# A change to a kernel

A Trainium2 kernel in raw Bass. Each change is traced through the code before it is run; then its result is given, and at the end why.

## The inputs

From the reference program:

~~~python
kernel_name = 'mk_vit_tower_d1_tok_img768_r4_37714f'
~~~

The reference program's inputs, by name, type and shape:

~~~text
x: float32 [64, 3, 112, 112]
L0_tok_ln1_g: float32 [3840]
L0_tok_ln1_b: float32 [3840]
L0_tok_w1: float32 [3840, 192]
L0_tok_b1: float32 [192]
L0_tok_ln2_g: float32 [960]
L0_tok_ln2_b: float32 [960]
L0_tok_w2: float32 [960, 192]
L0_tok_b2: float32 [192]
L0_attn_ln_g: float32 [192]
L0_attn_ln_b: float32 [192]
L0_attn_qw: float32 [192, 192]
L0_attn_qb: float32 [192]
L0_attn_kw: float32 [192, 192]
L0_attn_kb: float32 [192]
L0_attn_vw: float32 [192, 192]
L0_attn_vb: float32 [192]
L0_attn_inw: float32 [576, 192]
L0_attn_inb: float32 [576]
L0_attn_mow: float32 [192, 192]
L0_attn_mob: float32 [192]
L0_attn_ow: float32 [192, 192]
L0_attn_ob: float32 [192]
L0_ffn_norm1_w: float32 [192]
L0_ffn_norm1_b: float32 [192]
L0_ffn_qkv_w: float32 [576, 192]
L0_ffn_qkv_b: float32 [576]
L0_ffn_proj_w: float32 [192, 192]
L0_ffn_proj_b: float32 [192]
L0_ffn_norm2_w: float32 [192]
L0_ffn_norm2_b: float32 [192]
L0_ffn_w_gate: float32 [192, 8]
L0_ffn_W1: float32 [8, 192, 768]
L0_ffn_b1: float32 [8, 768]
L0_ffn_W2: float32 [8, 768, 192]
L0_ffn_b2: float32 [8, 192]
~~~

## The kernel

This version passes the check below. Parts that the changes do not touch are left out, as marked.

~~~python
from contextlib import ExitStack
import concourse.bass as bass
from concourse import mybir
F32 = mybir.dt.float32
BF16 = mybir.dt.bfloat16
I32 = mybir.dt.int32
U32 = mybir.dt.uint32
ALU = mybir.AluOpType
ACT = mybir.ActivationFunctionType
X = mybir.AxisListType.X
P = 128
B = 64
G = 7
T = G * G
D = 192
H2 = D // 2
# ... lines 17 to 20 left out
KC = CELL * CELL * CH // P
PATCH = 5 * CELL * CELL * CH
WAVE = PATCH // 4
NA = 7 * B
NB = 6 * B
# ... lines 26 to 29 left out
FRONT = 3
AH = 12
AHD = D // AH
NP = B // 2
E = 8
HID = 768
HC = HID // P
# ... lines 37 to 42 stand in the diff
UNIT_AT = [(1, 2, 16), (2, 1, 16), (3, 0, 32)]
C_ID = 0
C_MK = C_ID + P
# ... lines 46 to 49 left out
C_EPS = C_NH + 2
C_EI = C_EPS + 2
C_VAL = C_EI + E
C_ER = C_VAL + 2
# ... lines 54 to 60 stand in the diff
            if not full and not 0 <= t - lag < n:
                return None
            return (t - lag, (u - lag) % unroll, k + (u - lag) // unroll)
        return item
    first = -(-(depth - 1) // unroll)
    last = n // unroll
    for t in range(first * unroll):
        slot(at(t, t // unroll, t % unroll, False))
    with eng.Fori(first, last) as k:
        for u in range(unroll):
            slot(at(unroll * k + u, k, u, True))
    for t in range(last * unroll, n + depth - 1):
        slot(at(t, t // unroll, t % unroll, False))
class Windows:
    def __init__(self, nc, ctx, sb, sem, A, const, ones, xnT, wqkv, colg, mowT, owT, hall, base_d, h2_d, pe1, pt1, pp, s):
        self.nc, self.const, self.xnT, self.wqkv, self.colg, self.mowT, self.owT = nc, const, xnT, wqkv, colg, mowT, owT
        self.hall, self.base_d, self.h2_d, self.pe1, self.pt1, self.pp, self.s = hall, base_d, h2_d, pe1, pt1, pp, s
        own = ExitStack()
        self.stg = sb("stg", [H2 + 1, 2, 2, 3, P], to=own)
        self.qkv = sb("qkv", [P, 2, 3, 3 * D], to=own)
        self.prod = sb("prod", [P, 3, 3, D], to=own)
        self.sc = sb("sc", [P, 3, 3, WH], to=own)
        self.ex = sb("ex", [P, 3, 3, WH], to=own)
        self.mx = sb("mx", [P, 3, WH], to=own)
        self.ob = sb("ob", [P, 3, D], to=own)
        self.oT = sb("oT", [H2, 2, 3 * P], to=own)
        self.gall = sb("gall", [H2, 2, POS, B], to=own)
        self.g12 = sb("g12", [H2, 2, 15, B], to=own)
        self.accT = sb("accT", [H2, 2, 2 * TT, B], to=own)
        self.st3 = sb("st3", [H2 + 1, 2, 2, P], to=own)
        own.close()
        self.stg_set, self.stg_used, self.qkv_mm, self.qkv_out, self.qkv_free = sem("stg_set"), sem("stg_used"), sem("qkv_mm"), sem("qkv_out"), sem("qkv_free")
        self.w_sc, self.w_ex, self.w_o, self.o_T, self.o_out = sem("w_sc"), sem("w_ex"), sem("w_o"), sem("o_T"), sem("o_out")
        self.so_mm, self.so_out, self.pooled, self.gelu_set, self.acc_set = sem("so_mm"), sem("so_out"), sem("pooled"), sem("gelu_set"), sem("acc_set")
        self.st3_set, self.st3_used, self.mix_mm, self.h2_set = sem("st3_set"), sem("st3_used"), sem("mix_mm"), sem("h2_set")
    def gpsimd(self, pool):
# ... lines 97 to 99 left out
        def slot(item):
            if (it := item(0)):
                i, u, _ = it
                pool.wait_ge(self.stg_used, i + 1)
                for h in range(2):
                    src = xnT[:, h, bass.ds(FRONT + 6 * i, 6), :].rearrange("p (w s) b -> p s w b", s=3)
# ... lines 106 to 108 left out
        def mix(item):
            i, u, _ = item(0)
# ... lines 111 to 114 left out
    def tensor(self, pe):
        nc, mm = self.nc, self.nc.tensor.matmul
        pe1, pt1, pp, stg = self.pe1, self.pt1, self.pp, self.stg
        ident = self.const[:, C_ID:C_ID + P]
# ... lines 119 to 129 left out
        def slot(item):
            a, c = item(0), item(2)
            if c:
                i, u, _ = c
# ... lines 134 to 139 left out
            if a:
                i, u, _ = a
                pe.wait_ge(self.stg_set, i + 1)
                qkv(i, u, 0)
            if c:
                i, u, _ = c
# ... lines 146 to 151 left out
            if a:
                i, u, _ = a
# ... lines 154 to 157 left out
        def mix(item):
            i, u, _ = item(0)
# ... lines 160 to 165 left out
    def scalar(self, act):
        nc = self.nc
        pe1, pt1, pp, gall, colg = self.pe1, self.pt1, self.pp, self.gall, self.colg
# ... lines 169 to 174 left out
        def slot(item):
            a, b, c = item(0), item(1), item(2)
            if c:
                i, u, _ = c
# ... lines 179 to 182 left out
            if c:
                i, u, _ = c
                act.wait_ge(self.so_mm, i + 1)
                for m in range(2):
                    dst = gall[:, m, bass.ds(6 * i, 6), :].rearrange("p (w s) b -> p s w b", s=3)
# ... lines 188 to 192 left out
            if b:
                i, u, _ = b
# ... lines 195 to 202 left out
    def vector(self, dve):
        nc, v, xnT, qkv, prod = self.nc, self.nc.vector, self.xnT, self.qkv, self.prod
        dve.wait_ge(self.s["xh_out"], 25)
        for src, dst, n in ((FRONT, FRONT + 48, 15), (FRONT + 48, FRONT + 63, 3)):
# ... lines 207 to 219 left out
        def slot(item):
            if not (it := item(1)):
                return
            i, u, _ = it
# ... lines 224 to 228 left out
            sc, ex, mx = self.sc, self.ex, self.mx
# ... lines 230 to 266 left out
        def mix(item):
            i, u, _ = item(0)
            dve.wait_ge(self.mix_mm, i + 1)
            row = self.hall[:, bass.ds(i, 1), :].rearrange("p o d -> p (o d)")
            v.tensor_tensor(row, row, self.pp[:, u, 0:D], ALU.add).then_inc(self.h2_set, 1)
        run_slots(dve, TT, 1, mix)
    def sync(self, sp, bs_st, last):
        for n in range(4):
            sp.wait_ge(bs_st[n], 112)
        sp.dma_start(self.hall[:, 0:TT], self.base_d.rearrange("(i t) b d -> (t b) i d", t=2)).then_inc(self.s["base_ld"], 16)
        for g in range(5):
            sp.wait_ge(self.h2_set, 5 * g + 5)
            for q in range(2):
                dst = self.h2_d.rearrange("b (i t) d -> t b i d", t=2)[q, :, 5 * g:5 * g + 5, :]
# ... lines 281 to 296 stand in the diff
        self.st = sb("st", [P, 32], to=own)
        self.bn = sb("bn", [P, 2, 6], to=own)
        self.xh2 = sb("xh2", [P, D], to=own)
# ... lines 300 to 302 left out
        self.vbd = sb("vbd", [P, 2, 6, 2 * (AHD + 1)], to=own)
        self.pm = sb("pm", [P, AH, B], to=own)
        self.mx2 = sb("mx2", [P, AH], to=own)
# ... lines 306 to 313 stand in the diff
        self.i8 = sb("i8", [P, E], U32, to=own)
        self.idx = sb("idx", [P, 2], to=own)
# ... lines 316 to 363 stand in the diff
                g.tensor_tensor(st[:, 2:3], st[:, 1:2], eps, ALU.add)
                pool.drain()
                g.tensor_tensor(st[:, 2:3], st[:, 2:3], mhalf, ALU.pow)
# ... lines 367 to 373 left out
                g.tensor_tensor(st[:, 3:4], st[:, 3:4], mhalf, ALU.pow).then_inc(self.a_r, 1)
            if c:
                i = c[0]
                pool.wait_ge(self.c_var, i + 1)
                g.tensor_tensor(st[:, 8:9], st[:, 7:8], eps, ALU.add)
                pool.drain()
                g.tensor_tensor(st[:, 8:9], st[:, 8:9], mhalf, ALU.pow).then_inc(self.c_r, 1)
# ... lines 381 to 410 stand in the diff
        dve.wait_ge(self.s["h2_st"], 160)
        dve.drain()
        v.memset(self.pm[:], 0.0)
        v.memset(self.vbd[:], 0.0)
        dve.drain()
        v.memset(self.vbd[0:T, :, :, AHD:AHD + 1], 1.0)
        v.memset(self.vbd[B:B + T, :, :, 2 * AHD + 1:2 * AHD + 2], 1.0)
        v.memset(self.acc[:], 0.0)
# ... lines 419 to 429 stand in the diff
            return t[:, bass.ds(i, 1), :].rearrange("p o d -> p (o d)")
        def stats(src, k, bnk):
            v.bn_stats(self.bn[:, bnk], src)
# ... lines 433 to 451 stand in the diff
                    for h in range(2):
# ... lines 453 to 504 stand in the diff
                dve.drain()
                v.tensor_tensor(t[:, 1:3], self.oh[:], t[:, 0:1].to_broadcast([P, 2, E]), ALU.mult)
# ... lines 507 to 525 stand in the diff
        dve.drain()
        v.tensor_scalar(cnt256, cnt, 1 / ROWS, None, ALU.mult)
        dve.drain()
# ... lines 529 to 538 left out
        dve.drain()
        v.tensor_tensor(ge, js.unsqueeze(2).to_broadcast([P, NT, E]), cum.unsqueeze(1).to_broadcast([P, NT, E]), ALU.is_ge)
        dve.drain()
# ... lines 542 to 613 stand in the diff
                    last = f(self.xT2[0:H2, h], pt1[0:H2, 0, h * P:(h + 1) * P], ACT.Identity, bias=colg[:, h, 4:5], scale=colg[:, h, 3:4])
                last.then_inc(self.a_xT, 1)
            if n1 is not None:
                act.wait_ge(self.b_pv, n1)
                for m in range(2):
                    for e in range(2):
                        src = pp[m * B:m * B + T, 0, 256:256 + D].rearrange("p (h e d) -> p h e d", e=2, d=AHD)[:, :, e]
                        last = f(self.vbd[e * B:e * B + T, m, :, e * (AHD + 1):e * (AHD + 1) + AHD], src, ACT.Copy)
                last.then_inc(self.a_v, 1)
# ... lines 623 to 629 stand in the diff
            i, u, h = b
            act.wait_ge(self.e_T, i + 1)
            f(self.xsT[:].rearrange("p h n -> p (h n)"), pt1[0:H2, 0, :], ACT.Copy).then_inc(self.e_xT, 1)
        def hidden(item):
# ... lines 634 to 636 left out
            act.wait_ge(self.y_free, i + 1)
# ... lines 638 to 643 left out
            act.drain().then_inc(self.e_free, 1)
# ... lines 645 to 648 left out
    def tensor(self, pe):
        nc, mm, T_, pe1, pt1, pp = self.nc, self.nc.tensor.matmul, self.nc.tensor.transpose, self.pe1, self.pt1, self.pp
        ident, const = self.const[:, C_ID:C_ID + P], self.const
# ... lines 652 to 658 stand in the diff
                pe.wait_ge(self.b_on, n2)
                for m in range(2):
                    for h in range(2):
# ... lines 662 to 673 stand in the diff
                pe.wait_ge(self.a_k, n1)
                for g in range(2):
                    for m in range(2):
                        for h in range(2):
                            rows = H2 + h
                            mm(pp[0:H2, g, m * P:(m + 1) * P], self.wqk[0:rows, h, g * D + m * H2:g * D + (m + 1) * H2],
                               self.xT2[0:rows, h], start=(h == 0), stop=(h == 1))
# ... lines 681 to 686 stand in the diff
                    last = T_(pe1[:, n // 4, (n % 4) * P:(n % 4 + 1) * P], self.pm[:, 2 * n:2 * n + 2].rearrange("p h k -> p (h k)"), ident)
                last.then_inc(self.b_pT, 1)
            if n3 is not None:
                pe.wait_ge(self.c_out, n3 + 1)
                mm(pe1[:, 2, 256:256 + D], self.onT[0:H2, 0], self.wproj[0:H2, 0], start=True, stop=False)
                mm(pe1[:, 2, 256:256 + D], self.onT[:, 1], self.wproj[:, 1], start=False, stop=True).then_inc(self.c_proj, 1)
            if n5 is not None:
                pe.wait_ge(self.d_out, n5 + 1)
                for h in range(2):
                    last = mm(pe1[:, 3, 256:256 + E], self.xnT2[:, h], self.wgate[:, h], start=(h == 0), stop=(h == 1))
                last.then_inc(self.d_lg, 1)
            if n2 is not None:
                pe.wait_ge(self.b_pTo, n2 + 1)
                pe.wait_ge(self.a_v, n2 + 1)
# ... lines 701 to 705 left out
            if n0 is not None:
                pe.wait_ge(self.a_x, n0 + 1)
                pe.wait_ge(self.a_xT, n0)
# ... lines 709 to 717 stand in the diff
                pe.wait_ge(self.b_on, n2 + 1)
                pe.wait_ge(self.c_var, n2)
# ... lines 720 to 726 stand in the diff
        def expert(item):
            if (b := item(2)):
                i, u, h = b
                pe.wait_ge(self.e_xT, i + 1)
                for n in range(HC):
                    if n % 2 == 0:
                        pe.wait_ge(self.e_g, 3 * i + n // 2 + 1)
                    for m in range(2):
                        last = mm(pe1[:, n // 2, (n % 2) * ROWS:(n % 2 + 1) * ROWS], self.w1[:, u, m, n * P:(n + 1) * P], self.xsT[:, m], start=(m == 0), stop=(m == 1))
                    if n % 2:
                        last.then_inc(self.e_h, 1)
            if (a := item(1)):
                i, u, h = a
                pe.wait_ge(self.e_w[u], 48 * h + 48)
                pe.wait_ge(self.e_xT, i)
                for k in range(2):
                    for n in range(2):
                        last = T_(pt1[0:H2, 0, n * ROWS + k * P:n * ROWS + (k + 1) * P], self.xs[:, u, k, n * H2:(n + 1) * H2], ident)
                last.then_inc(self.e_T, 1)
            if (c := item(3)):
                i, u, h = c
                pe.wait_ge(self.e_g, 3 * i + 6)
                pe.wait_ge(self.e_w2[u], 32 * h + 32)
                pe.wait_ge(self.y_free, i + 1)
                for k in range(2):
                    for n in range(HC):
                        last = mm(pp[:, u, k * D:(k + 1) * D], self.hT[:, u, n, k * P:(k + 1) * P], self.w2[:, u, n], start=(n == 0), stop=(n == HC - 1))
                last.then_inc(self.e_y, 1)
        run_slots(pe, NT, 5, expert)
    def sync(self, sp):
        A, hall = self.A, self.hall
        sp.wait_ge(self.init, 2)
        for dst, src in ((self.wqk[0:H2], A["qkvT"]), (self.wqk[H2:H2 + 1, 1], A["qkvb"]), (self.wproj[0:H2], A["projT"]),
                         (self.wproj[H2:H2 + 1, 1], A["projb"]), (self.wgate[:], A["wgate"]), (self.n2[:, 0], A["n2"][0:1].to_broadcast([P, D])),
                         (self.n2[:, 1], A["n2"][1:2].to_broadcast([P, D]))):
            sp.dma_start(dst, src).then_inc(self.hw_ld, 16)
        for q in range(2):
            src = self.h2_d.rearrange("(i q) t d -> q t i d", q=2)[q, 0:T]
            for g in range(2):
                sp.dma_start(hall[q * B:q * B + T, 16 * g:16 * g + 16], src[:, 16 * g:16 * g + 16]).then_inc(self.h_ld, 16)
        sp.dma_start(self.xs_d[E * R:E * R + ROWS].rearrange("(k p) d -> p k d", k=2), self.zero[:]).then_inc(self.zero_st, 16)
        sp.wait_ge(self.meta_set, 1)
# ... lines 769 to 783 stand in the diff
            if b:
                i, u, h = b
                e = sp.value_load(self.meta[0:1, 0, bass.ds(i, 1)], min_val=0, max_val=E - 1)
# ... lines 787 to 802 stand in the diff
    with ctx:
        def sem(name):
            return ctx.enter_context(nc.semaphore(name))
        def ps(name, shape):
            return ctx.enter_context(nc.psum_tensor(name, shape, F32))
        def sb(name, shape, dt=F32, to=None):
            return (to or ctx).enter_context(nc.sbuf_tensor(name, shape, dt))
        def dram(name, shape, dt=F32):
# ... lines 811 to 818 stand in the diff
        xnT = sb("xnT", [H2, 2, FRONT + POS, B])
        wqkv = sb("wqkv", [H2 + 1, 2, 3 * D])
        colg = sb("colg", [H2, 2, 5])
# ... lines 822 to 854 left out
        pe1 = ps("pe1", [P, 4, 512])
        pt1 = ps("pt1", [P, 2, 512])
        pp = ps("pp", [P, 2, 512])
        c_ld, w_ld, w_ld2 = sem("c_ld"), sem("w_ld"), sem("w_ld2")
        ones_set = sem("ones_set")
        bias_mm, bias_out = sem("bias_mm"), sem("bias_out")
        wm_set, sum_mm, sum_out = sem("wm_set"), sem("sum_mm"), sem("sum_out")
        fold_mm, fold_out = sem("fold_mm"), sem("fold_out")
        x_ld = [sem("x_ld0"), sem("x_ld1"), sem("x_ld6")]
        raw_ld = sem("raw_ld")
        wave_set, wsq_set, sq_half, sq_free, sqs_set = sem("wave_set"), sem("wsq_set"), sem("sq_half"), sem("sq_free"), sem("sqs_set")
        tok_mm, tok_free = sem("tok_mm"), sem("tok_free")
        xh_set, xh_T, xh_out = sem("xh_set"), sem("xh_T"), sem("xh_out")
        bs_set = sem("bs_set")
        var_set, var_r = sem("var_set"), sem("var_r")
        hvar_set, hvar_r = sem("hvar_set"), sem("hvar_r")
        bs_st = [sem(f"bs_st{n}") for n in range(4)]
        NTOK = 25
# ... lines 873 to 879 stand in the diff
                return "last", 6, 14 * r + 6, 7
            i, j = (0, pos) if pos < 3 else (1, pos - 4)
# ... lines 882 to 888 left out
        def _(sp):
            sp.dma_start(const[:], A["consts"]).then_inc(c_ld, 16)
            for dst, src in ((gb[:], A["gb"]), (trow[:], A["tok_b"]), (w2[:], A["w2"])):
                sp.dma_start(dst, src).then_inc(w_ld, 16)
            for s in range(5):
                sp.dma_start(w1[:, s], A["w1"][:, s]).then_inc(w_ld, 16)
            for dst, src in ((inw[:], A["inw"]), (qkw[:], A["qkw"]), (inb[H2:H2 + 1, :], A["inb"]),
                             (colg[:], A["cols"]), (mowT[:], A["mowT"]), (owT[0:H2], A["owT"]), (owT[H2:H2 + 1, 1, :], A["ob"])):
                sp.dma_start(dst, src).then_inc(w_ld2, 16)
            def load_x(i, b):
                if b < 2:
                    sp.dma_start(xm[:, b].rearrange("p a c n -> p a (c n)"), A["xm"][bass.ds(i, 2)].rearrange("a p f -> p a f")).then_inc(x_ld[b], 16)
                else:
                    sp.dma_start(x6[:].rearrange("p a c n -> p (a c n)"), A["x6"][bass.ds(i, 1)].rearrange("a p f -> p (a f)")).then_inc(x_ld[2], 16)
# ... lines 903 to 937 left out
        def _(act):
            def squares(u, b, loads, a):
                act.wait_ge(x_ld[b], loads)
                act.wait_ge(sq_free, 2 * u + a + 1)
                src = xm[:, b, a].rearrange("p c n -> p (c n)") if b < 2 else x6[:, 2 * a:2 * a + 2].rearrange("p q c n -> p (q c n)")
# ... lines 943 to 946 left out
            def store(n, pos, r):
                _, _, t0, dt = tile_of(r, pos)
# ... lines 949 to 956 left out
            def put_T(n, pos, r):
                _, _, t0, dt = tile_of(r - 1, 6) if pos == 0 else tile_of(r, pos - 1)
                act.wait_ge(xh_T, n + 1)
                for h in range(2):
                    src = pt1[0:H2, pos % 2, h * P:(h + 1) * P].rearrange("p (t b) -> p t b", t=2)
                    for q in range(1 if dt == 1 else 2):
                        dst = xnT[:, h, bass.ds(FRONT + t0 + q * dt, 3 - dt if dt == 1 else 1), :]
# ... lines 964 to 990 left out
        def _(pool):
            nc.gpsimd.memset(ones[:], 1.0).then_inc(ones_set, 1)
            nc.gpsimd.memset(xh[:, 2], 0.0).then_inc(ones_set, 1)
            def add_squares(u, b, a):
                pool.wait_ge(sq_half, 2 * u + a + 1)
                if b < 2:
                    dst = sqs[:, b, a]
                    src = [sqt[:, c * NA:(c + 1) * NA] for c in range(KC)]
# ... lines 999 to 1234 left out
def lay_out(inputs):
# ... lines 1236 to 1330 left out
    c[:, C_VAL] = real
    c[:, C_VAL + 1] = np.where(real, 0, FAR)
    c[:, C_ER:C_ER + E] = np.arange(E) * R
# ... lines 1334 to 1339 stand in the diff
    import numpy as np
    import concourse.bacc as bacc
# ... lines 1342 to 1349 left out
~~~

## The check

Each version is built for the chip and then run in the instruction-level simulator with its race detector on. The run must end, and the outputs must be finite and agree with the reference within bounds. A version can fail by a data race, a semaphore race, a deadlock, NaN or inf, wrong values, a read of memory that it has not written, or a refusal by the build. The simulator fills memory that was never written with NaN and refuses most reads of bytes that still belong to an earlier tile. The race detector takes semaphore waits and drains, with what follows from them, as order. Queue order serves between TensorE's matmuls and transposes, except in the row-tile case below; on another engine it does not order a compute instruction's write after an earlier compute instruction's read, whatever the distance. It also counts as data races, when nothing orders them, two engines on one PSUM bank and 32-partition quadrant, reads included; two matmuls from different row tiles of one tiling mode into one bank and quadrant; and two Pool instructions in which different Q7 cores both read or both write the same 16 partitions, the cores being counted from each operand's start partition. A wait on an engine's compute instruction covers its earlier compute instructions. Most reads of SBUF or PSUM bytes last written under another tensor's name are refused, padding included.

## Change 1, to the kernel above

~~~diff
--- before.py
+++ after.py
@@ -37,6 +37,7 @@
 ROWS = 256
 NT = (2 * B * T + E * (ROWS - 1)) // ROWS
 R = B * T + ROWS
+DX = D + 1
 NROW = E * R + ROWS
 FAR = 1 << 20
 TT = (T + 1) // 2
@@ -54,7 +55,8 @@
 C_J = C_ER + E
 C_L8 = C_J + NT
 C_TRI = C_L8 + E * E
-NCONST = C_TRI + P
+C_ROW = C_TRI + P
+NCONST = C_ROW + 2 * NP
 def run_slots(eng, n, depth, slot, unroll=2):
     def at(t, k, u, full):
         def item(lag):
@@ -281,16 +283,16 @@
                 sp.dma_start(dst, self.hall[q * B:(q + 1) * B, 5 * g:5 * g + 5]).then_inc(self.s["h2_st"], 16)
         sp.wait_ge(self.s["h2_st"], 160)
 class Heads:
-    def __init__(self, nc, ctx, sb, sem, A, const, ones, colg, hall, h2_d, xs_d, ys_d, out, pe1, pt1, pp, s):
+    def __init__(self, nc, ctx, sb, sem, A, const, ones, colg, hall, h2_d, xs_d, yy_d, out, pe1, pt1, pp, s):
         self.nc, self.A, self.const, self.ones, self.colg, self.hall = nc, A, const, ones, colg, hall
-        self.h2_d, self.xs_d, self.ys_d, self.out = h2_d, xs_d, ys_d, out
+        self.h2_d, self.xs_d, self.yy_d, self.out = h2_d, xs_d, yy_d, out
         self.pe1, self.pt1, self.pp, self.s = pe1, pt1, pp, s
         self.wqk = sb("wqk", [H2 + 1, 2, 3 * D])
         self.wproj = sb("wproj", [H2 + 1, 2, D])
         self.wgate = sb("wgate", [H2, 2, E])
         self.n2 = sb("n2", [P, 2, D])
         self.gates = sb("gates", [P, NP, 2])
-        self.dest = sb("dest", [P, NP, 2], I32)
+        self.egs = sb("egs", [P, NP])
         self.meta = sb("meta", [1, 3, NT], I32)
         own = ExitStack()
         self.x2 = sb("x2", [P, NP, D], to=own)
@@ -306,8 +308,8 @@
         self.pT = sb("pT", [P, 6, P], to=own)
         self.on = sb("on", [P, D], to=own)
         self.onT = sb("onT", [H2 + 1, 2, P], to=own)
-        self.xn = sb("xn", [P, D], to=own)
-        self.xsrc = sb("xsrc", [P, D], to=own)
+        self.xn = sb("xn", [P, 2, D], to=own)
+        self.xsrc = sb("xsrc", [P, 2, 2, DX], to=own)
         self.xnT2 = sb("xnT2", [H2, 2, P], to=own)
         self.lg = sb("lg", [P, E], to=own)
         self.m8 = sb("m8", [P, E], to=own)
@@ -316,48 +318,47 @@
         self.oh = sb("oh", [P, 2, E], to=own)
         self.ohs = sb("ohs", [P, E], to=own)
         self.acc = sb("acc", [P, E], to=own)
-        self.eg = sb("eg", [P, 1], to=own)
         self.t8 = sb("t8", [P, 3, E], to=own)
         self.df = sb("df", [P, 2], to=own)
-        self.dst = sb("dst", [P, 2], I32, to=own)
-        self.zero = sb("zero", [P, 2, D], to=own)
+        self.dst = sb("dst", [P, 2, 2], I32, to=own)
+        self.zero = sb("zero", [P, 2, DX], to=own)
         self.mf = sb("mf", [P, 6, NT * E], to=own)
-        self.nf = sb("nf", [P, 5, E], to=own)
-        self.idxs = sb("idxs", [P, NP, 2], to=own)
-        self.offs = sb("offs", [P, NP * 2, E], to=own)
+        self.nf = sb("nf", [P, 4, E], to=own)
         own.close()
+        self.xdum = sb("xdum", [P, 2])
+        self.yl = sb("yl", [P, 4, 4, 2, D])
         ex = ExitStack()
         self.w1 = sb("ew1", [H2, 2, 2, HID], to=ex)
         self.b1 = sb("eb1", [P, 2, HC], to=ex)
         self.w2 = sb("ew2", [P, 2, HC, D], to=ex)
         self.b2 = sb("eb2", [P, 2, D], to=ex)
-        self.xs = sb("xs", [P, 2, 2, D], to=ex)
+        self.xs = sb("xs", [P, 2, 2, DX], to=ex)
+        self.yix = sb("yix", [P, 2, 2], I32, to=ex)
         self.xsT = sb("xsT", [H2, 2, ROWS], to=ex)
         self.hT = sb("hT", [P, 2, HC, ROWS], to=ex)
         self.ys = sb("ys", [P, 2, 2, D], to=ex)
         ex.close()
-        self.yg = sb("yg", [P, 4, 2, D], to=ctx)
-        self.di = sb("di", [P, 4, 2], I32)
         self.a_var, self.a_r, self.a_x, self.a_T, self.a_xT = sem("a_var"), sem("a_r"), sem("a_x"), sem("a_T"), sem("a_xT")
         self.a_qkv, self.a_q, self.a_v, self.a_k, self.b_s, self.b_sub = sem("a_qkv"), sem("a_q"), sem("a_v"), sem("a_k"), sem("b_s"), sem("b_sub")
         self.b_ex, self.b_pT, self.b_pTo, self.b_pv, self.b_on = sem("b_ex"), sem("b_pT"), sem("b_pTo"), sem("b_pv"), sem("b_on")
         self.c_T, self.c_out, self.c_proj, self.c_var, self.c_r = sem("c_T"), sem("c_out"), sem("c_proj"), sem("c_var"), sem("c_r")
         self.c_xn, self.c_nT, self.d_out, self.d_lg, self.d_oh = sem("c_xn"), sem("c_nT"), sem("d_out"), sem("d_lg"), sem("d_oh")
-        self.d_rank, self.d_eg, self.d_dst, self.scat, self.d_src = sem("d_rank"), sem("d_eg"), sem("d_dst"), sem("scat"), sem("d_src")
+        self.d_rank, self.d_eg, self.d_dst, self.d_src = sem("d_rank"), sem("d_eg"), sem("d_dst"), sem("d_src")
         self.h_ld, self.hw_ld, self.init, self.tot, self.meta_set = sem("h_ld"), sem("hw_ld"), sem("init"), sem("tot"), sem("meta_set")
         self.zero_st, self.e_T, self.e_xT, self.e_h, self.e_g = sem("zero_st"), sem("e_T"), sem("e_xT"), sem("e_h"), sem("e_g")
-        self.e_y, self.e_out, self.e_free, self.y_free, self.g_free = sem("e_y"), sem("e_out"), sem("e_free"), sem("y_free"), sem("g_free")
-        self.o_st, self.res_set = sem("o_st"), sem("res_set")
+        self.e_y, self.e_out, self.e_free, self.y_free, self.yl_set = sem("e_y"), sem("e_out"), sem("e_free"), sem("y_free"), sem("yl_set")
+        self.o_st, self.res_set, self.d_lgo, self.xs_used, self.o_set = sem("o_st"), sem("res_set"), sem("d_lgo"), sem("xs_used"), sem("o_set")
+        self.scat = [sem("scat0"), sem("scat1")]
         self.e_w = [sem("e_w0"), sem("e_w1")]
         self.e_w2 = [sem("e_w20"), sem("e_w21")]
         self.e_st = [sem("e_st0"), sem("e_st1")]
-        self.gat = [sem(f"gat{n}") for n in range(4)]
+        self.y_ld = [sem(f"y_ld{n}") for n in range(4)]
     def gpsimd(self, pool):
         nc, st, g = self.nc, self.st, self.nc.gpsimd
         pool.wait_ge(self.init, 2)
         eps, mhalf = self.const[:, C_EPS:C_EPS + 1], self.const[:, C_NH:C_NH + 1]
         def slot(item):
-            a, c, d = item(0), item(3), item(5)
+            a, c, d = item(0), item(3), item(6)
             if a:
                 i = a[0]
                 pool.wait_ge(self.a_var, i + 1)
@@ -381,30 +382,32 @@
                 rows = [t[:, bass.ds(i, 1), :].rearrange("p o d -> p (o d)") for t in (self.hall, self.x2)]
                 g.tensor_tensor(rows[0], rows[0], rows[1], ALU.add).then_inc(self.res_set, 1)
             if d:
-                i = d[0]
+                i, u, _ = d
                 pool.wait_ge(self.d_src, i + 1)
                 pool.wait_ge(self.d_dst, i + 1)
-                at = self.dest[:, bass.ds(i, 1), :].rearrange("p o k -> p (o k)")
-                g.tensor_copy(self.dst[:], at)
+                g.tensor_copy(self.xsrc[:, u, :, D:DX], self.const[:, C_ROW:C_ROW + 2 * NP].rearrange("p (i k) -> p i k", k=2)[:, bass.ds(i, 1), :].rearrange("p o k -> p k o"))
                 pool.drain()
                 for k in range(2):
-                    g.indirect_dma_start(self.xs_d[:, :], bass.IndirectOffsetOnAxis(ap=self.dst[:, k:k + 1], axis=0),
-                                         self.xsrc[:], None, bounds_check=E * R - 1, oob_is_err=False).then_inc(self.scat, 16)
-        run_slots(pool, NP, 6, slot, unroll=1)
-        pool.wait_ge(self.meta_set, 1)
-        pool.wait_ge(self.e_st[0], NT // 2 * 16)
-        pool.wait_ge(self.e_st[1], NT // 2 * 16)
-        def gather(item):
-            i, u, _ = item(0)
-            pool.wait_ge(self.g_free, i + 1)
-            at = self.dest[:, bass.ds(i, 1), :].rearrange("p o k -> p (o k)")
-            g.tensor_copy(self.di[:, u], at)
-            pool.drain()
-            for k in range(2):
-                g.indirect_dma_start(self.yg[:, u, k], None, self.ys_d[:, :],
-                                     bass.IndirectOffsetOnAxis(ap=self.di[:, u, k:k + 1], axis=0),
-                                     bounds_check=NT * ROWS - 1, oob_is_err=False).then_inc(self.gat[u], 16)
-        run_slots(pool, NP, 1, gather, unroll=4)
+                    g.indirect_dma_start(self.xs_d[:, :], bass.IndirectOffsetOnAxis(ap=self.dst[:, u, k:k + 1], axis=0),
+                                         self.xsrc[:, u, k], None, bounds_check=E * R - 1, oob_is_err=False).then_inc(self.scat[u], 16)
+        run_slots(pool, NP, 7, slot)
+        held = self.xdum[:, 0:1], self.xdum[:, 1:2]
+        def expert(item):
+            if (a := item(4)):
+                i, u, _ = a
+                pool.wait_ge(self.e_out, i + 1)
+                g.tensor_tensor(held[0], held[1], held[1], ALU.add)
+                pool.drain()
+                for k in range(2):
+                    g.indirect_dma_start(self.yy_d[:, :], bass.IndirectOffsetOnAxis(ap=self.yix[:, u, k:k + 1], axis=0),
+                                         self.ys[:, u, k], None, bounds_check=2 * NP * P - 1, oob_is_err=False).then_inc(self.e_st[u], 16)
+            if (b := item(2)):
+                i, u, h = b
+                pool.wait_ge(self.e_w[u], 48 * h + 48)
+                pool.wait_ge(self.e_st[u], 32 * h)
+                g.tensor_tensor(held[0], held[1], held[1], ALU.add)
+                g.tensor_copy(self.yix[:, u], self.xs[:, u, :, D:DX].rearrange("p k o -> p (k o)")).then_inc(self.xs_used, 1)
+        run_slots(pool, NT, 5, expert)
     def vector(self, dve):
         nc, v, st, const, hall, x2 = self.nc, self.nc.vector, self.st, self.const, self.hall, self.x2
         pe1, pp = self.pe1, self.pp
@@ -419,11 +422,15 @@
         v.memset(self.xT2[H2:H2 + 1, 1], 1.0)
         v.memset(self.onT[H2:H2 + 1, 1], 1.0)
         v.memset(self.zero[:], 0.0)
+        v.memset(self.xdum[:], 0.0)
         v.memset(hall[:], 0.0)
+        dve.drain()
+        v.memset(self.zero[:, :, D:DX], float(FAR))
         dve.drain().then_inc(self.init, 2)
         dve.drain().then_inc(self.e_free, 2)
         dve.drain().then_inc(self.y_free, 2)
         dve.drain().then_inc(self.e_g, 3)
+        dve.drain().then_inc(self.xs_used, 2)
         dve.wait_ge(self.h_ld, 64)
         dve.wait_ge(self.hw_ld, 16 * 7)
         def row(t, i):
@@ -433,19 +440,55 @@
             dve.drain()
             v.bn_aggr(st[:, k:k + 2], self.bn[:, bnk])
         def slot(item):
-            n0, n1, n2, n3, n4, n5 = (item(lag) and item(lag)[0] for lag in range(6))
-            dve.drain()
+            n0, n1, n2, n3, n4, n6 = (item(lag) and item(lag)[0] for lag in (0, 1, 2, 3, 4, 6))
+            if n4 is not None:
+                xn = self.xn[:, item(4)[1]]
+            lg = self.lg
+            dve.drain()
+            if n6 is not None:
+                dve.wait_ge(self.d_lg, n6 + 1)
+                v.tensor_copy(lg[:], pe1[:, 3, 256:256 + E]).then_inc(self.d_lgo, 1)
+            if n4 is not None:
+                dve.wait_ge(self.c_r, n4 + 1)
+                dve.wait_ge(self.d_src, n4)
+                v.tensor_scalar(xn, row(x2, n4), st[:, 6:7], st[:, 8:9], ALU.subtract, ALU.mult)
+            dve.drain()
+            if n6 is not None:
+                v.max(self.m8[:], lg[:])
+            if n4 is not None:
+                v.tensor_tensor(xn, xn, self.n2[:, 0], ALU.mult)
+            dve.drain()
+            if n6 is not None:
+                v.max_index(self.i8[:], self.m8[:], lg[:])
+                dve.wait_ge(self.d_eg, n6)
+                v.tensor_tensor(st[:, 12:13], self.m8[:, 1:2], self.m8[:, 0:1], ALU.subtract)
+            if n4 is not None:
+                v.tensor_tensor(xn, xn, self.n2[:, 1], ALU.add).then_inc(self.c_xn, 1)
+            if n0 is not None:
+                v.bn_stats(self.bn[:, 0], row(hall, n0))
+            dve.drain()
+            if n6 is not None:
+                v.tensor_copy(self.idx[:], self.i8[:, 0:2])
+            if n0 is not None:
+                v.bn_aggr(st[:, 0:2], self.bn[:, 0]).then_inc(self.a_var, 1)
             if n2 is not None:
                 dve.wait_ge(self.b_s, n2 + 1)
                 sc = pe1[:, 0:2, 0:6 * T].rearrange("p n (h k) -> p n h k", h=6)
                 v.tensor_reduce(self.mx2[:].rearrange("p (n h) -> p n h", n=2), sc, X, ALU.max)
-                dve.drain()
+            dve.drain()
+            if n2 is not None:
                 v.tensor_tensor(self.pm[:].rearrange("p (n h) k -> p n h k", n=2)[:, :, :, 0:T], sc,
                                 self.mx2[:].rearrange("p (n h) -> p n h", n=2).unsqueeze(3).to_broadcast([P, 2, 6, T]),
                                 ALU.subtract).then_inc(self.b_sub, 1)
+            if n6 is not None:
+                for k in range(2):
+                    v.tensor_scalar(self.oh[:, k], const[:, C_EI:C_EI + E], self.idx[:, k:k + 1], const[:, C_VAL:C_VAL + 1],
+                                    ALU.is_equal, ALU.mult)
+                dve.drain()
+                v.tensor_tensor(self.ohs[:], self.oh[:, 0], self.oh[:, 1], ALU.add).then_inc(self.d_oh, 1)
             if n0 is not None:
-                stats(row(hall, n0), 0, 0)
-                dve.drain().then_inc(self.a_var, 1)
+                dve.wait_ge(self.a_r, n0 + 1)
+                v.tensor_scalar(row(x2, n0), row(hall, n0), st[:, 0:1], st[:, 2:3], ALU.subtract, ALU.mult)
             if n1 is not None:
                 dve.wait_ge(self.a_qkv, n1 + 1)
                 for m in range(2):
@@ -453,52 +496,26 @@
                         k = pp[0:H2, 1, h * P + m * B:h * P + m * B + T].unsqueeze(1).to_broadcast([H2, 6, T])
                         last = v.tensor_tensor(self.kbd[:, m, h], k, const[0:H2, C_KM:C_KM + 6].unsqueeze(2).to_broadcast([H2, 6, T]), ALU.mult)
                 last.then_inc(self.a_k, 1)
+            dve.drain()
             if n0 is not None:
-                dve.wait_ge(self.a_r, n0 + 1)
-                v.tensor_scalar(row(x2, n0), row(hall, n0), st[:, 0:1], st[:, 2:3], ALU.subtract, ALU.mult)
-                dve.drain()
                 v.tensor_scalar(self.xh2[:], row(x2, n0), st[:, 3:4], None, ALU.mult).then_inc(self.a_x, 1)
-            if n4 is not None:
-                dve.wait_ge(self.c_r, n4 + 1)
-                dve.wait_ge(self.c_nT, n4)
-                dve.wait_ge(self.d_src, n4)
-                v.tensor_scalar(self.xn[:], row(x2, n4), st[:, 6:7], st[:, 8:9], ALU.subtract, ALU.mult)
-                dve.drain()
-                v.tensor_tensor(self.xn[:], self.xn[:], self.n2[:, 0], ALU.mult)
-                dve.drain()
-                v.tensor_tensor(self.xn[:], self.xn[:], self.n2[:, 1], ALU.add).then_inc(self.c_xn, 1)
             if n3 is not None:
                 dve.wait_ge(self.c_proj, n3 + 1)
                 v.tensor_tensor(row(x2, n3), row(x2, n3), pe1[:, 2, 256:256 + D], ALU.add)
                 dve.drain()
-                stats(row(x2, n3), 6, 1)
-                dve.drain().then_inc(self.c_var, 1)
-            if n5 is not None:
-                dve.wait_ge(self.d_lg, n5 + 1)
-                v.tensor_copy(self.lg[:], pe1[:, 3, 256:256 + E])
-                dve.drain()
-                v.max(self.m8[:], self.lg[:])
-                dve.drain()
-                v.max_index(self.i8[:], self.m8[:], self.lg[:])
-                v.tensor_tensor(st[:, 12:13], self.m8[:, 1:2], self.m8[:, 0:1], ALU.subtract)
-                dve.drain()
-                v.tensor_copy(self.idx[:], self.i8[:, 0:2])
-                v.tensor_copy(row(self.idxs, n5), self.i8[:, 0:2])
-                dve.drain()
-                for k in range(2):
-                    v.tensor_scalar(self.oh[:, k], const[:, C_EI:C_EI + E], self.idx[:, k:k + 1], const[:, C_VAL:C_VAL + 1],
-                                    ALU.is_equal, ALU.mult)
-                dve.drain()
-                v.tensor_tensor(self.ohs[:], self.oh[:, 0], self.oh[:, 1], ALU.add).then_inc(self.d_oh, 1)
+                v.bn_stats(self.bn[:, 1], row(x2, n3))
+            o = pe1[:, 1, 0:AH * (AHD + 1)].rearrange("p (h d) -> p h d", h=AH)
             if n2 is not None:
                 dve.wait_ge(self.b_pv, n2 + 1)
-                o = pe1[:, 1, 0:AH * (AHD + 1)].rearrange("p (h d) -> p h d", h=AH)
                 v.reciprocal(self.mx2[:], o[:, :, AHD:AHD + 1].rearrange("p h o -> p (h o)"))
-                dve.drain()
+            dve.drain()
+            if n2 is not None:
                 v.tensor_tensor(self.on[:].rearrange("p (h d) -> p h d", h=AH), o[:, :, 0:AHD],
                                 self.mx2[:].unsqueeze(2).to_broadcast([P, AH, AHD]), ALU.mult).then_inc(self.b_on, 1)
-            if n5 is not None:
-                dve.wait_ge(self.d_rank, n5 + 1)
+            if n3 is not None:
+                v.bn_aggr(st[:, 6:8], self.bn[:, 1]).then_inc(self.c_var, 1)
+            if n6 is not None:
+                dve.wait_ge(self.d_rank, n6 + 1)
                 t = self.t8
                 v.tensor_tensor(t[:, 0], self.pt1[:, 1, 0:E], const[:, C_ER:C_ER + E], ALU.add)
                 v.tensor_tensor(self.acc[:], self.acc[:], self.ohs[:], ALU.add)
@@ -507,19 +524,12 @@
                 dve.drain()
                 v.tensor_reduce(self.df[:], t[:, 1:3], X, ALU.add)
                 dve.drain()
-                v.tensor_scalar(row(self.dest, n5), self.df[:], const[:, C_VAL + 1:C_VAL + 2], None, ALU.add).then_inc(self.d_dst, 1)
-                dve.wait_ge(self.d_eg, n5 + 1)
-                v.tensor_scalar(st[:, 13:14], self.eg[:], 1.0, None, ALU.add)
-                dve.drain()
-                g1, g2 = (self.gates[:, bass.ds(n5, 1), k:k + 1].rearrange("p o k -> p (o k)") for k in range(2))
-                v.reciprocal(g1, st[:, 13:14])
-                dve.drain()
-                v.tensor_tensor(g2, g1, self.eg[:], ALU.mult)
-        run_slots(dve, NP, 6, slot, unroll=1)
+                v.tensor_scalar(self.dst[:, item(6)[1]], self.df[:], const[:, C_VAL + 1:C_VAL + 2], None, ALU.add).then_inc(self.d_dst, 1)
+        run_slots(dve, NP, 7, slot)
         dve.drain().then_inc(self.tot, 1)
         dve.wait_ge(self.tot, 2)
         nf, mf = self.nf, self.mf
-        cnt, cnt256, nt, cum, off = (nf[:, n] for n in range(5))
+        cnt, cnt256, nt, cum = (nf[:, n] for n in range(4))
         ge = mf[:, 0].rearrange("p (j e) -> p j e", e=E)
         js, ers = const[:, C_J:C_J + NT], const[:, C_ER:C_ER + E]
         v.tensor_copy(cnt, pe1[:, 3, 0:E])
@@ -542,72 +552,75 @@
         te, tl = mf[:, 3, 0:NT], mf[:, 4, 0:NT]
         v.tensor_reduce(te, ge, X, ALU.add)
         v.tensor_tensor(mf[:, 5].rearrange("p (j e) -> p j e", e=E), ge, nt.unsqueeze(1).to_broadcast([P, NT, E]), ALU.mult)
-        v.tensor_tensor(off, cum, nt, ALU.subtract)
         dve.drain()
         v.tensor_reduce(tl, mf[:, 5].rearrange("p (j e) -> p j e", e=E), X, ALU.add)
-        v.scalar_tensor_tensor(off, off, float(ROWS), ers, ALU.mult, ALU.subtract)
-        v.tensor_tensor(self.offs[:], self.idxs[:].rearrange("p i k -> p (i k)").unsqueeze(2).to_broadcast([P, 2 * NP, E]),
-                        const[:, C_EI:C_EI + E].unsqueeze(1).to_broadcast([P, 2 * NP, E]), ALU.is_equal)
         dve.drain()
         v.tensor_tensor(tl, js, tl, ALU.subtract)
-        v.tensor_tensor(self.offs[:], self.offs[:], off.unsqueeze(1).to_broadcast([P, 2 * NP, E]), ALU.mult)
         dve.drain()
         v.tensor_scalar(tl, tl, float(ROWS), None, ALU.mult)
-        v.tensor_reduce(self.idxs[:].rearrange("p i k -> p (i k)"), self.offs[:], X, ALU.add)
         dve.drain()
         v.scalar_tensor_tensor(tl, te, float(R), tl, ALU.mult, ALU.add)
         dve.drain()
         v.tensor_scalar(self.meta[:, 0], te[0:1], float(E - 1), None, ALU.min)
         v.tensor_scalar(self.meta[:, 1], tl[0:1], float(E * R), None, ALU.min)
         v.tensor_tensor(self.meta[:, 2, 0:E], cnt[0:1], ers[0:1], ALU.add)
-        dve.wait_ge(self.scat, 32 * NP)
-        v.tensor_tensor(self.dest[:], self.dest[:], self.idxs[:], ALU.add)
         dve.drain().then_inc(self.meta_set, 1)
+        dve.wait_ge(self.d_eg, NP)
+        g1, g2 = self.gates[:, :, 0], self.gates[:, :, 1]
+        v.tensor_scalar(g1, self.egs[:], 1.0, None, ALU.add)
+        dve.drain()
+        v.reciprocal(g1, g1)
+        dve.drain()
+        v.tensor_tensor(g2, g1, self.egs[:], ALU.mult)
+        for n in range(2):
+            dve.wait_ge(self.scat[n], 16 * NP)
+        v.memset(self.yl[:], 0.0).then_inc(self.yl_set, 1)
         def expert(item):
             if not (c := item(3)):
                 return
             i, u, h = c
             dve.wait_ge(self.e_y, i + 1)
             dve.wait_ge(self.e_w2[u], 32 * h + 32)
-            dve.wait_ge(self.e_st[u], 16 * h)
+            dve.wait_ge(self.e_st[u], 32 * h)
             v.tensor_tensor(self.ys[:, u], pp[:, u, 0:2 * D].rearrange("p (k d) -> p k d", k=2),
                             self.b2[:, u:u + 1, :].to_broadcast([P, 2, D]), ALU.add).then_inc(self.e_out, 1)
             dve.drain().then_inc(self.y_free, 1)
         run_slots(dve, NT, 5, expert)
         dve.wait_ge(self.res_set, NP)
-        v.memset(self.yg[:], 0.0).then_inc(self.g_free, 4)
-        def combine(item):
-            i, u, h = item(0)
-            dve.wait_ge(self.gat[u], 32 * h + 32)
+        for n in range(NP // 4):
+            dve.wait_ge(self.y_ld[n % 4], 32 * (n // 4) + 32)
             for k in range(2):
-                v.scalar_tensor_tensor(row(hall, i), self.yg[:, u, k], self.gates[:, bass.ds(i, 1), k:k + 1].rearrange("p o k -> p (o k)"),
-                                       row(hall, i), ALU.mult, ALU.add)
-                dve.drain()
-            dve.drain().then_inc(self.g_free, 1)
-        run_slots(dve, NP, 1, combine, unroll=4)
+                for i in range(4):
+                    m = 4 * n + i
+                    v.scalar_tensor_tensor(hall[:, m], self.yl[:, n % 4, i, k], self.gates[:, m, k:k + 1], hall[:, m], ALU.mult, ALU.add)
+                dve.drain()
+            dve.drain().then_inc(self.o_set, 1)
     def scalar(self, act):
         nc, f, pe1, pt1, pp, colg = self.nc, self.nc.scalar.activation, self.pe1, self.pt1, self.pp, self.colg
         act.wait_ge(self.init, 2)
         def slot(item):
-            n0, n1, n2, n5 = (item(lag) and item(lag)[0] for lag in (0, 1, 2, 5))
+            n0, n1, n2, n5, n6 = (item(lag) and item(lag)[0] for lag in (0, 1, 2, 5, 6))
             if n5 is not None:
-                act.wait_ge(self.c_nT, n5 + 1)
-                f(self.xnT2[:], pe1[0:H2, 3, 0:2 * P].rearrange("p (h n) -> p h n", h=2), ACT.Copy).then_inc(self.d_out, 1)
+                u = item(5)[1]
+                act.wait_ge(self.c_xn, n5 + 1)
+                act.wait_ge(self.scat[u], 32 * item(5)[2])
+                f(self.xsrc[:, u, :, 0:D], self.xn[:, u:u + 1].to_broadcast([P, 2, D]), ACT.Copy).then_inc(self.d_src, 1)
             if n2 is not None:
                 act.wait_ge(self.b_sub, n2 + 1)
                 f(self.pm[:, :, 0:T], self.pm[:, :, 0:T], ACT.Exp, scale=AHD ** -0.5).then_inc(self.b_ex, 1)
             if n1 is not None:
                 act.wait_ge(self.a_qkv, n1 + 1)
                 f(self.qT[:], pp[0:H2, 0, 0:2 * P].rearrange("p (h n) -> p h n", h=2), ACT.Copy).then_inc(self.a_q, 1)
+            if n5 is not None:
+                act.wait_ge(self.c_nT, n5 + 1)
+                f(self.xnT2[:], pe1[0:H2, 3, 0:2 * P].rearrange("p (h n) -> p h n", h=2), ACT.Copy).then_inc(self.d_out, 1)
             if n2 is not None:
                 act.wait_ge(self.b_pT, n2 + 1)
                 f(self.pT[:, 0:4].rearrange("p h n -> p (h n)"), pe1[:, 0], ACT.Copy)
                 f(self.pT[:, 4:6].rearrange("p h n -> p (h n)"), pe1[:, 1, 0:2 * P], ACT.Copy).then_inc(self.b_pTo, 1)
-            if n5 is not None:
-                act.wait_ge(self.scat, 32 * n5)
-                f(self.xsrc[:], self.xn[:], ACT.Copy).then_inc(self.d_src, 1)
-                act.wait_ge(self.d_oh, n5 + 1)
-                f(self.eg[:], self.st[:, 12:13], ACT.Exp).then_inc(self.d_eg, 1)
+            if n6 is not None:
+                act.wait_ge(self.d_oh, n6 + 1)
+                f(self.egs[:, bass.ds(n6, 1)], self.st[:, 12:13], ACT.Exp).then_inc(self.d_eg, 1)
             if n0 is not None:
                 act.wait_ge(self.a_T, n0 + 1)
                 for h in range(2):
@@ -623,7 +636,7 @@
             if n2 is not None:
                 act.wait_ge(self.c_T, n2 + 1)
                 f(self.onT[0:H2], pe1[0:H2, 2, 0:2 * P].rearrange("p (h n) -> p h n", h=2), ACT.Copy).then_inc(self.c_out, 1)
-        run_slots(act, NP, 6, slot, unroll=1)
+        run_slots(act, NP, 7, slot)
         def expert(item):
             if not (b := item(1)):
                 return
@@ -652,7 +665,7 @@
         pe.wait_ge(self.init, 2)
         pe.wait_ge(self.hw_ld, 16 * 7)
         def slot(item):
-            n0, n1, n2, n3, n5 = (item(lag) and item(lag)[0] for lag in (0, 1, 2, 3, 5))
+            n0, n1, n2, n3, n5, n6 = (item(lag) and item(lag)[0] for lag in (0, 1, 2, 3, 5, 6))
             if n2 is not None:
                 pe.wait_ge(self.a_q, n2 + 1)
                 pe.wait_ge(self.a_k, n2 + 1)
@@ -662,12 +675,6 @@
                         last = mm(pe1[m * B:(m + 1) * B, h, 0:6 * T], self.qT[:, h, m * B:(m + 1) * B],
                                   self.kbd[:, m, h].rearrange("p h k -> p (h k)"), start=True, stop=True)
                 last.then_inc(self.b_s, 1)
-            if n5 is not None:
-                pe.wait_ge(self.c_xn, n5 + 1)
-                pe.wait_ge(self.d_oh, n5)
-                for h in range(2):
-                    last = T_(pe1[0:H2, 3, h * P:(h + 1) * P], self.xn[:, h * H2:(h + 1) * H2], ident)
-                last.then_inc(self.c_nT, 1)
             if n1 is not None:
                 pe.wait_ge(self.a_xT, n1 + 1)
                 pe.wait_ge(self.a_v, n1)
@@ -681,6 +688,12 @@
                 for h in range(2):
                     last = mm(pp[:, 0, 256:256 + D], self.xT2[0:H2 + h, h], self.wqk[0:H2 + h, h, 2 * D:3 * D], start=(h == 0), stop=(h == 1))
                 last.then_inc(self.a_qkv, 1)
+            if n5 is not None:
+                pe.wait_ge(self.c_xn, n5 + 1)
+                pe.wait_ge(self.d_lgo, n5)
+                for h in range(2):
+                    last = T_(pe1[0:H2, 3, h * P:(h + 1) * P], self.xn[:, item(5)[1], h * H2:(h + 1) * H2], ident)
+                last.then_inc(self.c_nT, 1)
             if n2 is not None:
                 pe.wait_ge(self.b_ex, n2 + 1)
                 for n in range(6):
@@ -709,9 +722,9 @@
                 for h in range(2):
                     last = T_(pt1[0:H2, 0, h * P:(h + 1) * P], self.xh2[:, h * H2:(h + 1) * H2], ident)
                 last.then_inc(self.a_T, 1)
-            if n5 is not None:
-                pe.wait_ge(self.d_oh, n5 + 1)
-                pe.wait_ge(self.d_dst, n5)
+            if n6 is not None:
+                pe.wait_ge(self.d_oh, n6 + 1)
+                pe.wait_ge(self.d_dst, n6)
                 mm(pt1[:, 1, 0:E], self.ones[:], self.acc[:], start=True, stop=False)
                 mm(pt1[:, 1, 0:E], const[:, C_TRI:C_TRI + P], self.ohs[:], start=False, stop=True).then_inc(self.d_rank, 1)
             if n2 is not None:
@@ -720,7 +733,7 @@
                 for h in range(2):
                     last = T_(pe1[0:H2, 2, h * P:(h + 1) * P], self.on[:, h * H2:(h + 1) * H2], ident)
                 last.then_inc(self.c_T, 1)
-        run_slots(pe, NP, 6, slot, unroll=1)
+        run_slots(pe, NP, 7, slot)
         pe.wait_ge(self.tot, 1)
         mm(pe1[:, 3, 0:E], self.ones[:], self.acc[:], start=True, stop=True).then_inc(self.tot, 1)
         pe.wait_ge(self.meta_set, 1)
@@ -769,15 +782,18 @@
         for e in range(E):
             at = sp.value_load(self.meta[0:1, 2, e:e + 1], min_val=0, max_val=E * R - ROWS)
             sp.dma_start(self.xs_d[bass.ds(at, ROWS)].rearrange("(k p) d -> p k d", k=2), self.zero[:]).then_inc(self.zero_st, 16)
-        sp.wait_ge(self.scat, 32 * NP)
+        for n in range(2):
+            sp.wait_ge(self.scat[n], 16 * NP)
         sp.wait_ge(self.zero_st, 16 * (E + 1))
+        sp.wait_ge(self.d_eg, NP)
         def slot(item):
-            a, b, c = item(0), item(1), item(4)
+            a, b = item(0), item(1)
             if a:
                 i, u, h = a
                 e = sp.value_load(self.meta[0:1, 0, bass.ds(i, 1)], min_val=0, max_val=E - 1)
                 at = sp.value_load(self.meta[0:1, 1, bass.ds(i, 1)], min_val=0, max_val=E * R)
                 sp.wait_ge(self.e_free, i + 1)
+                sp.wait_ge(self.xs_used, i + 1)
                 sp.dma_start(self.w1[:, u], A["W1"][bass.ds(e, 1)].rearrange("e p h f -> p (e h) f")).then_inc(self.e_w[u], 16)
                 sp.dma_start(self.b1[:, u], A["b1"][bass.ds(e, 1)].rearrange("e p c -> p (e c)")).then_inc(self.e_w[u], 16)
                 sp.dma_start(self.xs[:, u], self.xs_d[bass.ds(at, ROWS)].rearrange("(k p) d -> p k d", k=2)).then_inc(self.e_w[u], 16)
@@ -787,16 +803,23 @@
                 sp.wait_ge(self.y_free, i + 1)
                 sp.dma_start(self.w2[:, u], A["W2"][bass.ds(e, 1)].rearrange("e p c d -> p (e c) d")).then_inc(self.e_w2[u], 16)
                 sp.dma_start(self.b2[:, u], A["b2"][bass.ds(e, 1)].to_broadcast([P, D])).then_inc(self.e_w2[u], 16)
-            if c:
-                i, u, h = c
-                sp.wait_ge(self.e_out, i + 1)
-                sp.dma_start(self.ys_d[bass.ds(i * ROWS, ROWS)].rearrange("(k p) d -> p k d", k=2), self.ys[:, u]).then_inc(self.e_st[u], 16)
-        run_slots(sp, NT, 5, slot)
-        for g in range(8):
-            sp.wait_ge(self.g_free, 4 * g + 8)
+        run_slots(sp, NT, 2, slot)
+        sp.wait_ge(self.yl_set, 1)
+        for n in range(2):
+            sp.wait_ge(self.e_st[n], NT // 2 * 32)
+        def load(n):
             for q in range(2):
-                dst = self.out.rearrange("(i q) t d -> q t i d", q=2)[q, :, 4 * g:4 * g + 4]
-                sp.dma_start(dst, hall[q * B:q * B + T, 4 * g:4 * g + 4]).then_inc(self.o_st, 16)
+                src = self.yy_d.rearrange("(i q t k) d -> q t i k d", q=2, t=B, k=2)[q, 0:T, 4 * n:4 * n + 4]
+                sp.dma_start(self.yl[q * B:q * B + T, n % 4], src).then_inc(self.y_ld[n % 4], 16)
+        for n in range(4):
+            load(n)
+        for n in range(NP // 4):
+            sp.wait_ge(self.o_set, n + 1)
+            for q in range(2):
+                dst = self.out.rearrange("(i q) t d -> q t i d", q=2)[q, :, 4 * n:4 * n + 4]
+                sp.dma_start(dst, hall[q * B:q * B + T, 4 * n:4 * n + 4]).then_inc(self.o_st, 16)
+            if n + 4 < NP // 4:
+                load(n + 4)
         sp.wait_ge(self.o_st, 256)
 def build(nc, A, out, stop=99):
     ctx = ExitStack()
@@ -811,8 +834,8 @@
             return nc.dram_tensor(name, shape, dt, kind="Internal").ap()
         base_d = dram("base_d", [2 * TT, B, D])
         h2_d = dram("h2_d", [B, 2 * TT, D])
-        xs_d = dram("xs_d", [NROW, D])
-        ys_d = dram("ys_d", [NT * ROWS, D])
+        xs_d = dram("xs_d", [NROW, DX])
+        yy_d = dram("yy_d", [NP * P * 2, D])
         const = sb("const", [P, NCONST])
         ones = sb("ones", [P, P])
         ident = const[:, C_ID:C_ID + P]
@@ -873,7 +896,7 @@
         s = {"xh_out": xh_out, "tok_free": tok_free, "base_ld": sem("base_ld"), "h2_st": sem("h2_st")}
         hall = sb("hall", [P, NP, D])
         wins = Windows(nc, ctx, sb, sem, A, const, ones, xnT, wqkv, colg, mowT, owT, hall, base_d, h2_d, pe1, pt1, pp, s) if stop >= 2 else None
-        heads = Heads(nc, ctx, sb, sem, A, const, ones, colg, hall, h2_d, xs_d, ys_d, out, pe1, pt1, pp, s) if stop >= 4 else None
+        heads = Heads(nc, ctx, sb, sem, A, const, ones, colg, hall, h2_d, xs_d, yy_d, out, pe1, pt1, pp, s) if stop >= 4 else None
         block = ctx.enter_context(nc.Block())
         def tile_of(r, pos):
             if pos == 3:
@@ -1334,6 +1357,7 @@
     c[:, C_J:C_J + NT] = np.arange(NT)
     c[:, C_L8:C_L8 + E * E] = (np.arange(E)[:, None] >= np.arange(E)[None]).reshape(-1)
     c[:, C_TRI:C_TRI + P] = p[:, None] < p[None]
+    c[:, C_ROW:] = (2 * (P * np.arange(NP)[None, :, None] + p[:, None, None]) + np.arange(2)).reshape(P, -1)
     g["consts"] = c
     return g
 def kernel(**inputs):
~~~

### Trace

1. The diff, hunk by hunk.
- `DX = 193`; `const` gains `C_ROW`, 64 columns of row ids.
- SBUF: `dest` becomes `egs`; `xn`, `xsrc`, `dst` get a slot index; `zero`, `xs` widen to DX; `xdum`, `yl`, `yix` are new; `yg`, `di`, `idxs`, `offs`, `eg` go.
- Semaphores: `scat[2]`, `y_ld[4]`, `yl_set`, `d_lgo`, `xs_used`, `o_set`.
- Pool: scatter at lag 6 with an id column; an expert loop scatters `ys` into `yy_d`.
- DVE: slot reordered, routing at lag 6, gates after the loop, final combine from `yl`.
- ACT and PE: lags 5 and 6, unroll 2.
- SP: wait on `xs_used`, loads of `yl`, output stores on `o_set`.

2. Numbers. NP = 32; NT = (6272 + 2040)//256 = 32. `scat[u]` gets 32 per item over 16 items, 512 = `16 * NP`. `e_st[u]` likewise 512 = `NT // 2 * 32`. `o_st`: 8 groups × 2 × 16 = 256. With unroll 2, item j has u = j % 2 and h = j // 2 (item 5 at slot 11, lag 6: k = 5, u = 1, giving (1−6)%2 = 1 and 5 − 3 = 2).

3. Placement. `own.close()` frees the head tensors, so `xdum` and `yl` start at the old base of `own`. `x2` is first there with 32 × 768 = 24576 bytes. `xdum` (8 bytes) lies on row 0 of `x2`. `yl` is 4·4·2·192·4 = 24576 bytes and covers the rest of `x2` plus a few bytes of `st`. The `ex` tensors follow from about `st` on.

4. Is `xdum` still under its own name when first read? DVE writes `v.memset(self.xdum[:], 0.0)` in the init block. Slot 0 then runs `v.tensor_scalar(row(x2, n0), row(hall, n0), ...)` with n0 = 0, which writes all 768 bytes of row 0 under the name `x2`, and slot 3 rewrites them. No later line writes `xdum` before Pool's expert loop. At expert slot 2, b = item 0 runs `g.tensor_tensor(held[0], held[1], held[1], ALU.add)` and reads `xdum[:, 1:2]`, bytes 4 to 7 of the old base. Their last writer was `x2`. The check refuses most reads of bytes last written under another tensor's name. This holds on every schedule that reaches that instruction, since the read follows `e_w`, `meta_set` and all head slots. The memset itself precedes the `x2` writes with drains between and conflicts with nothing.

5. Is there an earlier race on `st[:, 6:8]`? In slot t, `bn_aggr(st[:, 6:8])` for n3 ends the slot. The reader `tensor_scalar(xn, ..., st[:, 6:7], st[:, 8:9])` for n4 runs in the next slot after `c_r >= n4 + 1`. The next `bn_aggr` follows several drains. Pool reads `st[:, 7:8]` before raising `c_r`, and DVE waits for that first. Pool's next write of `st[:, 8:9]` waits on `c_var`, raised after DVE's read. Closed.

6. `st[:, 0:4]`. `bn_stats` then drain then `bn_aggr(...).then_inc(self.a_var, 1)`. The read for n0 waits on `a_r >= n0 + 1`. The next slot opens with `dve.drain()`. Pool's write for n0 + 1 waits on `a_var >= n0 + 2`, after DVE's reads of columns 2 and 3.

7. `xn[:, u]`, written for item j in DVE slot j + 4. Are the readers of item j − 2 done? `d_src >= j` covers ACT's copy of item j − 1. ACT waited on `c_nT >= j − 1` one slot earlier, before that copy, so PE's transpose of item j − 2 is covered as well. The dropped `c_nT` wait is replaced by that chain.

8. `xsrc[:, u]` and `dst[:, u]`. ACT waits on `scat[u] >= 32 * h`, which is all scatters of item j − 2 (item 2: 32; item 31: 480). Pool's copy into column 192 follows `d_src >= i + 1`, so it inherits that order, and `pool.drain()` precedes the scatters. DVE writes `dst[:, u]` for n6 in slot n6 + 6 after `d_src >= n6 + 2`. In slots 36 and 37 no n4 exists, but `d_lg` follows `d_out`, which ACT raises after its `scat[u]` wait for the same item. Both k scatters share `scat[u]`, and every wait takes the whole 32.

9. PSUM bank 3 of `pe1`. PE transposes for n5 after `d_lgo >= n5`, DVE's copy of the logits of item n5 − 1. ACT reads after `c_nT`. PE's logits matmul waits on `d_out >= n5 + 1`, and DVE reads after `d_lg`. The next transpose follows `d_lgo`. One engine at a time. Bank 1 of `pt1`: PE waits on `d_dst >= n6`; bank 0 is as before.

10. Banks 0 to 2. DVE's reads of bank 1 (`o`) follow `b_pv`, which follows `b_pTo`. The bank 2 read for n3 follows `c_proj`, which follows `c_out`. PE's transpose into bank 2 waits on `c_var >= n2`, raised after that read. `c_var` now comes just after `b_on` in the same DVE slot, and neither depends on the `c_T` of that slot.

11. `st[:, 12:13]`, `oh`, `ohs`, `acc`. DVE writes column 12 after `d_eg >= n6`; ACT reads after `d_oh >= n6 + 1`. `ohs` for n6 is written after DVE waited on `d_rank >= n6` in the previous slot. The `acc` update follows `d_rank >= n6 + 1`.

12. Is there a cycle? In slot t: DVE needs `d_lg` and `c_r` from slot t − 1 and `d_src >= t − 4` from ACT's first instruction in slot t, which needs `c_xn` from slot t − 1. Its `scat[u]` target belongs to item t − 7, scattered in Pool slot t − 1. PE's transpose needs `d_lgo >= t − 5`, DVE's first instruction in slot t. DVE's `a_r` wait needs Pool's part a of slot t, which needs only `a_var`. `a_qkv` precedes the moved transpose on PE. No cycle appears in the printed lines; the PV and Pool lines 367 to 373 and 701 to 705 are left out.

13. Hand-over to the expert tensors. SP waits on `meta_set`, both `scat[n] >= 512`, `zero_st` and `d_eg >= NP` before loading into `ex` space. Pool's reads of `x2` are in its head loop; `v.memset(self.yl[:], 0.0)` follows `scat` 512, raised by DMAs that Pool issued after a drain. The `yl` memset may touch the first bytes of `st`, and DVE has waited on `d_eg >= NP`.

14. After the finding. `xs_used` starts at 2; SP's load for item 2 waits for 3, Pool's copy of item 0. `yix` receives FAR for pad rows, dropped by the bounds check. Row id 2(128 i + p) + k equals the `(i q t k)` view with p = 64 q + t. In the combine, a drain separates k = 0 from k = 1, and `load(n + 4)` follows `o_set >= n + 1`. `y_ld` reaches 32 then 64, waited whole. SBUF growth is about 18 KiB (`yl` against `yg`); the total cannot be formed from the printed lines.

15. Weighing. The head loop shows no unordered pair and no cycle. The read of `held[1]` at Pool's expert slot 2 hits bytes that `x2` row 0 overwrote after the init memset, and it comes before any scatter into `yy_d`. A space refusal at build is possible but not shown. The forecast is a refused read of another tensor's bytes.

Verdict before the run: it reads memory that it has not written, or goes out of bounds (chance of passing: 7 in 100).

### Result

The version read memory that it had not written, or went out of bounds.

~~~text
RuntimeError: Attempt to read data for sbuf tensor xdum (id: 89) accessed memory that's potentially conflicting with
  - x2 (line 832, 
~~~

## Trying a fix

Step 4 found it: `xdum` (id: 89) is read where `x2`, row 0, was written last; the message is cut after line 832. The dummy needs bytes outside `own`, and allocating it before `own` opens keeps the single init memset valid. No other init-written tensor printed shares the slip.

~~~diff
--- before.py
+++ after.py
@@ -295,4 +295,5 @@
         self.egs = sb("egs", [P, NP])
         self.meta = sb("meta", [1, 3, NT], I32)
+        self.xdum = sb("xdum", [P, 2])
         own = ExitStack()
         self.x2 = sb("x2", [P, NP, D], to=own)
@@ -326,5 +327,4 @@
         self.nf = sb("nf", [P, 4, E], to=own)
         own.close()
-        self.xdum = sb("xdum", [P, 2])
         self.yl = sb("yl", [P, 4, 4, 2, D])
         ex = ExitStack()
~~~

No head or expert tensor now shares bytes with `xdum`, so its init memset stays the last write to `held[1]`. The expert branch keeps its total, `own` moves up by one small tensor, and `yl` then covers `x2` exactly. The main risk was hidden before: Pool rewrites `held[0]` in consecutive expert slots with no drain between, and the whole expert loop and combine run here for the first time. Chance of passing: 70 in 100.

The patched version failed with a data race.

~~~text
RaceCondition: Single-core race (core 0)
WRITE(xdum) without proper synchronization with prior op WRITE(xdum) which is Pool instruction #725, but this WRITE is only synchronized with Pool instructions through #722.
Prior Instruction I-2088 :  PL TensorTensor wait:S[e_st0]>=0 out=[dt.float32@xdum_set:[[2, 128], [1, 1]]] in=[dt.float32@xdum_set+1:[[2, 128], [1, 1]], dt.float32@xdum_set+1:[[2, 128], [1, 1]]] op=AluOpType.add 
Current Instruction I-2092 :  PL TensorTensor wait:S[e_st1]>=0 out=[dt.float32@xdum_set:[[2, 128], [1, 1]]] in=[dt.float32@xdum_set+1:[[2, 128], [1, 1]], dt.float32@xdum_set+1:[[2, 128], [1, 1]]] op=AluOpType.add 
~~~

### A second try, on top of the first

The first fault is gone: `xdum` is read under its own name, and a fault it hid now shows. I-2088 waits on `e_st0` >= 0, so it is the dummy add of item 0 in Pool's `if (b := item(2))`; I-2092 waits on `e_st1` >= 0, that of item 1 one slot later. Both write `held[0]`. The second is synchronized with Pool only through #722, the prior write being #725: no drain lies between, and neither `e_w[1]` nor `e_st[1]` follows item 0's add. Change 1's lines in `expert` set this off. Later slots have it too: `if (a := item(4))` drains after its own add, but the add of `b` one slot before precedes it undrained. One drain at the head of `expert` covers both orders; the drain in `a` covers the add of `b` in the same slot.

~~~diff
--- before.py
+++ after.py
@@ -394,4 +394,5 @@
         held = self.xdum[:, 0:1], self.xdum[:, 1:2]
         def expert(item):
+            pool.drain()
             if (a := item(4)):
                 i, u, _ = a
~~~

Every pair of consecutive writes to `held[0]` now has a drain between: the one opening the slot, or the one in `a`. The drain waits for Pool's own earlier work, whose waits are met independently of later slots, so it closes no cycle. Counts and space stay as they were. What remains is the rest of the expert loop, the loads of `yl` and the final combine, whose waits look whole but have not yet been run through. Chance of passing: 80 in 100.

The patched version passed the check.

The run confirms that both faults are gone and that the expert loop and combine finish; the patched version was not run on a chip. It cures the faults and keeps the change, but `pool.drain()` also opens slots 0 and 1, where nothing needs it, and in slots 3 to 34 it also waits for the `yix` copy of the slot before. Draining inside each branch is another place. Try 1's "the whole expert loop and combine run here for the first time" was false: that run stopped at item 1's add. No message showed the later-slot order named in try 2.

## Why change 1 failed

The first rule is the check's: most reads of bytes last written under another tensor's name are refused. The earlier kernel had no dummy tensor, and it filled `yg`, which also lay over freed tensors, only after the expert loop. Moving `xdum` ahead of `own` cures that read.

The second rule is that program order on Pool alone did not satisfy the race detector for these two writes of the same bytes: a drain has to come between, or a wait on something that follows the first write. The earlier Pool loops had one: each `g.tensor_copy` into `dst` or `di` was followed by `pool.drain()`, so the next item's copy came after it. The dummy add in `if (b := item(2))` had none: the waits on `e_w[1]` and `e_st[1]` lie before item 1's add, but neither follows item 0's.

By the code only the checker objects: no printed line reads `held[0]`, and in the failing version its write lands on `x2` bytes no longer in use. A chip run of this version: not run.

The trace in hindsight. The forecast before the run was right. Step 4 decided it, resting on step 3's placement, an assumption about the allocator that the message confirms for `xdum` on `x2`; the message names no row.

Step 14 is false in "SBUF growth is about 18 KiB (`yl` against `yg`)": `yg` was allocated after `ex.close()`, while `yl` precedes `ex`, so the expert tensors begin 24576 bytes plus `xdum` further above the base of `own`. Step 5 is false in saying that `bn_aggr(st[:, 6:8])` ends the slot: the `n6` block that writes `dst` follows it, though the ordering argued there still holds.

The doubt about space is settled: the build passed. Steps 6, 10 and 12 leaned on left-out lines; the patched version, which leaves the head loop as it was, passed without a race or a deadlock there.

No step examined the repeated writes of `held[0]`, and the refused read hid that race until the first try removed it.

To carry over. When a change allocates a tensor after an `ExitStack` is closed, find which freed tensor it lies on, and check that its initialising write comes after that tensor's last access and is ordered before the first read, even for a dummy operand. Check a dummy output too: repeated writes to it on Pool need a drain between them, or a wait on something that follows the earlier write, though nothing reads it.
